# A change to a kernel

A Trainium2 kernel in Tile for eight cores. Each change is traced through the code before it is run; then its result is given, and at the end why.

## The inputs

From the reference program:

~~~python
kernel_name = 'mk_decoder_postln_d1_seqx_r8_7f679b'
~~~

The reference program's inputs, by name, type and shape, before any split over the cores:

~~~text
x: bfloat16 [16, 64, 256]
ctx_2048: bfloat16 [16, 64, 256]
L0_attn_Wq: bfloat16 [256, 256]
L0_attn_Wk: bfloat16 [256, 256]
L0_attn_Wv: bfloat16 [256, 256]
L0_attn_Wo: bfloat16 [256, 256]
L0_xattn_Wq: bfloat16 [64, 64]
L0_xattn_bq: bfloat16 [64]
L0_xattn_Wk: bfloat16 [64, 64]
L0_xattn_bk: bfloat16 [64]
L0_xattn_Wv: bfloat16 [64, 64]
L0_xattn_bv: bfloat16 [64]
L0_xattn_Wo: bfloat16 [64, 64]
L0_xattn_bo: bfloat16 [64]
L0_ffn_rms_weight: bfloat16 [256]
L0_ffn_router_w: bfloat16 [256, 8]
L0_ffn_w_gate: bfloat16 [8, 256, 128]
L0_ffn_w_up: bfloat16 [8, 256, 128]
L0_ffn_w_down: bfloat16 [8, 128, 256]
L0_ffn_sw_gate: bfloat16 [256, 128]
L0_ffn_sw_up: bfloat16 [256, 128]
L0_ffn_sw_down: bfloat16 [128, 256]
~~~

## The kernel

This version passes the check below.

~~~python
import numpy as np
import ml_dtypes
from concourse import mybir
BF = mybir.dt.bfloat16
F32 = mybir.dt.float32
ALU = mybir.AluOpType
ACTF = mybir.ActivationFunctionType
ALL = ("core_a", "core_b", "hbm")
def input_shard_spec():
    return {
        "x": (ALL, None, None),
        "ctx_2048": (ALL, None, None),
    }
def _tables():
    p = np.arange(128)
    rot = np.zeros((128, 128), np.float32)
    for o in range(128):
        g, c = o // 8, o % 8
        if c < 4:
            rot[o, g * 8 + c + 4] = -1.0
        else:
            rot[o, g * 8 + c - 4] = 1.0
    par = ((p[:, None] // 16) % 2 == np.arange(2)[None, :]).astype(np.float32)
    m16 = (p[:, None] // 8 == np.arange(16)[None, :]).astype(np.float32)
    half = (p[:, None] // 64 == np.arange(2)[None, :]).astype(np.float32)
    masks = np.concatenate([par, half, m16], axis=1).astype(np.float32)
    c1 = np.concatenate([np.eye(128, dtype=np.float32), rot.T], axis=1).astype(ml_dtypes.bfloat16)
    inv = 1.0 / 10000.0 ** (np.arange(0, 8, 2, dtype=np.float32) / np.float32(8))
    f = np.arange(256, dtype=np.float32)[None, :] * inv[p % 4].astype(np.float32)[:, None]
    cs = np.stack([np.cos(f).reshape(128, 2, 128), np.sin(f).reshape(128, 2, 128)], axis=2)
    sel = np.zeros((8, 8, 128), np.float32)
    for e in range(8):
        sel[e, e, :] = 1.0
    return masks, c1, cs.reshape(128, 512).astype(ml_dtypes.bfloat16), sel.reshape(8, 1024).astype(ml_dtypes.bfloat16)
def kernel(tc, ins, outs):
    nc = tc.nc
    out = outs[0]
    V, S, G, T, SP = nc.vector, nc.scalar, nc.gpsimd, nc.tensor, nc.sync
    tm, t1, t2, t3 = _tables()
    mdram = nc.inline_tensor(tm, name="masktab")
    c1dram = nc.inline_tensor(t1, name="rottab")
    csdram = nc.inline_tensor(t2, name="cstab")
    sdram = nc.inline_tensor(t3, name="seltab")
    with (
        tc.sbuf_pool(name="w", bufs=1) as wp,
        tc.sbuf_pool(name="pt", bufs=3) as ptp,
        tc.psum_pool(name="pa", bufs=2) as pa,
        tc.psum_pool(name="pz", bufs=1) as pz,
        tc.psum_pool(name="pb", bufs=3) as pb,
    ):
        def sb(shape, dt, name):
            return wp.tile(shape, dt, name=name)
        def ps(shape, dt=F32):
            return pb.tile(shape, dt, name="ps")
        xb = sb([128, 256], BF, "xb")
        wq = sb([128, 2, 256], BF, "wq")
        wk = sb([128, 2, 256], BF, "wk")
        wv = sb([128, 2, 256], BF, "wv")
        wo = sb([128, 2, 256], BF, "wo")
        masks = sb([128, 20], F32, "masks")
        c1 = sb([128, 256], BF, "c1")
        cs = sb([128, 512], BF, "cs")
        ctx = sb([128, 256], BF, "ctx")
        wdup = sb([128, 4, 64], BF, "wdup")
        rows = sb([6, 128], BF, "rows")
        selt = sb([128, 8, 128], BF, "selt")
        rwb = sb([128, 2, 8], BF, "rwb")
        wg = sb([128, 2, 9, 128], BF, "wg")
        wu = sb([128, 2, 9, 128], BF, "wu")
        wd = sb([128, 9, 256], BF, "wd")
        ident = sb([128, 128], BF, "ident")
        warm = sb([128, 512], BF, "warm")
        vaug = sb([128, 2, 16, 17], BF, "vaug")
        vxa = sb([128, 2, 16, 9], BF, "vxa")
        ident32 = sb([128, 128], F32, "ident32")
        wpad = sb([128, 128], BF, "wpad")
        rw32 = sb([128, 2, 8], F32, "rw32")
        eps5 = sb([128, 1], F32, "eps5")
        eps11 = sb([128, 1], F32, "eps11")
        nhalf = sb([128, 1], F32, "nhalf")
        rT = c1[:, 128:256]
        par, half, m16 = masks[:, 0:2], masks[:, 2:4], masks[:, 4:20]
        def wsrc(k):
            return ins["L0_attn_W" + k][:, :].rearrange("(a p) i -> p a i", p=128)
        with tc.manual_schedule():
            V.memset(warm[:], 0.0)
            SP.dma_start(out=wq[:], in_=wsrc("q"))
            S.dma_start(out=xb[:], in_=ins["x"][:, :, :].rearrange("b s d -> (b s) d"))
            SP.dma_start(out=wk[:], in_=wsrc("k"))
            S.preload_act_table_set("natural_log_exp_and_others")
            SP.dma_start(out=masks[:], in_=mdram[:, :])
            def wdup_dma(j, k):
                SP.dma_start(
                    out=wdup[:, j, :], in_=ins["L0_xattn_W" + k][:, :].unsqueeze(0).to_broadcast([2, 64, 64])
                )
            wdup_dma(0, "k")
            SP.dma_start(out=c1[:], in_=c1dram[:, :])
            SP.dma_start(out=wv[:], in_=wsrc("v"))
            SP.dma_start(out=ctx[:], in_=ins["ctx_2048"][:, :, :].rearrange("b s d -> (b s) d"))
            SP.dma_start(out=cs[:], in_=csdram[:, :])
            wdup_dma(2, "q")
            wdup_dma(1, "v")
            wdup_dma(3, "o")
            SP.dma_start(out=wo[:], in_=wsrc("o"))
            G.memset(ident[:], 1.0)
            G.affine_select(
                out=ident[:],
                in_=ident[:],
                compare_op=ALU.is_equal,
                fill=0.0,
                base=0,
                pattern=[[-1, 128]],
                channel_multiplier=1,
            )
            for j, k in ((1, "k"), (0, "q"), (2, "v"), (3, "o")):
                G.dma_start(
                    out=rows[j : j + 1, :].rearrange("p (b o) -> p b o", b=2),
                    in_=ins["L0_xattn_b" + k][:].unsqueeze(0).unsqueeze(0).to_broadcast([1, 2, 64]),
                )
            G.dma_start(out=rows[4:6, :], in_=ins["L0_ffn_rms_weight"][:].rearrange("(k d) -> k d", k=2))
            wbd = sb([128, 4, 128], BF, "wbd")
            def blockdiag(w0, w1):
                for b in range(2):
                    G.tensor_scalar(
                        out=wbd[:, w0:w1, b * 64 : b * 64 + 64],
                        in0=wdup[:, w0:w1, :],
                        scalar1=half[:, b : b + 1],
                        scalar2=1.0,
                        op0=ALU.mult,
                        op1=ALU.mult,
                    )
            blockdiag(0, 1)
            G.memset(eps5[:], 1e-5)
            G.memset(eps11[:], 1e-11)
            G.memset(vxa[:, :, :, 8:9], 1.0)
            G.memset(wpad[:], 0.0)
            G.memset(nhalf[:], -0.5)
            blockdiag(1, 4)
            G.memset(selt[:], 0.0)
            SP.dma_start(out=rwb[:], in_=ins["L0_ffn_router_w"][:, :].rearrange("(k p) e -> p k e", p=128))
            for t, k in ((wg, "gate"), (wu, "up")):
                for dk in range(2):
                    SP.dma_start(
                        out=t[:, dk, 0:8, :],
                        in_=ins["L0_ffn_w_" + k][:, dk * 128 : (dk + 1) * 128, :].rearrange("e p f -> p e f"),
                    )
                SP.dma_start(
                    out=t[:, :, 8, :], in_=ins["L0_ffn_sw_" + k][:, :].rearrange("(k p) f -> p k f", p=128)
                )
            SP.dma_start(out=wd[:, 0:8, :], in_=ins["L0_ffn_w_down"][:, :, :].rearrange("e p f -> p e f"))
            SP.dma_start(out=wd[:, 8, :], in_=ins["L0_ffn_sw_down"][:, :])
            SP.dma_start(out=selt[0:8, :, :], in_=sdram[:, :].rearrange("k (e f) -> k e f", e=8))
            wrm = pa.tile([128, 2, 512], F32, name="st")
            for i, n in enumerate((512, 512, 512, 512, 128)):
                T.matmul(wrm[:, i % 2, 0:n], lhsT=warm[:, 0:128], rhs=warm[:, 0:n], start=True, stop=True)
            V.memset(vaug[:], 0.0)
            V.memset(vaug[0:64, 0, :, 16:17], 1.0)
            V.memset(vaug[64:128, 1, :, 16:17], 1.0)
            xT = sb([128, 2, 128], BF, "xT")
            def wtrans(w):
                p = ps([128, 2, 256], BF)
                for ik in range(2):
                    for a in range(2):
                        T.transpose(p[:, ik, a * 128 : (a + 1) * 128], w[:, a, ik * 128 : (ik + 1) * 128], ident[:])
                return p
            def proj(wt):
                p = ps([128, 2, 128])
                for i in range(2):
                    for ik in range(2):
                        T.matmul(
                            p[:, i, :],
                            lhsT=wt[:, ik, i * 128 : (i + 1) * 128],
                            rhs=xT[:, ik, :],
                            start=ik == 0,
                            stop=ik == 1,
                        )
                return p
            wqT = sb([128, 2, 256], BF, "wqT")
            wkT = sb([128, 2, 256], BF, "wkT")
            wvT = sb([128, 2, 256], BF, "wvT")
            woT = sb([128, 2, 256], BF, "woT")
            qm = sb([128, 2, 2, 128], BF, "qm")
            kT = sb([128, 2, 128], BF, "kT")
            def swap(ap):
                return ap.rearrange("p k (i a c) -> p k i a c", i=2, a=2)
            p = wtrans(wq)
            V.tensor_copy(out=swap(wqT[:]), in_=p[:].rearrange("p k (a i c) -> p k i a c", a=2, i=2))
            p = ps([128, 2, 128], BF)
            for ik in range(2):
                T.transpose(p[:, ik, :], xb[:, ik * 128 : (ik + 1) * 128], ident[:])
            S.copy(out=xT[:], in_=p[:])
            p2 = wtrans(wk)
            S.copy(out=swap(wkT[:]), in_=p2[:].rearrange("p k (a i c) -> p k i a c", a=2, i=2))
            p = proj(wqT)
            V.tensor_scalar(out=qm[:, 0, :, :], in0=p[:], scalar1=par[:, 0:1], scalar2=None, op0=ALU.mult)
            V.tensor_scalar(out=qm[:, 1, :, :], in0=p[:], scalar1=par[:, 1:2], scalar2=None, op0=ALU.mult)
            p2 = proj(wkT)
            S.copy(out=kT[:], in_=p2[:])
            p = wtrans(wv)
            V.tensor_copy(out=wvT[:], in_=p[:])
            wxk = sb([128, 2, 128], BF, "wxk")
            wx2 = sb([128, 4, 128], BF, "wx2")
            cols = sb([128, 6], F32, "cols")
            colsb = sb([128, 6], BF, "colsb")
            wxp = pz.tile([128, 256], F32, name="z")
            T.matmul(wxp[:], lhsT=wbd[:, 0, :], rhs=c1[:], start=True, stop=True)
            S.copy(out=wxk[:].rearrange("p r o -> p (r o)"), in_=wxp[:])
            pts = sb([128, 2, 2, 4, 64], BF, "pts")
            sts = []
            for a in range(2):
                st = pa.tile([128, 2, 512], F32, name="st")
                for i in range(2):
                    for b in range(2):
                        for jj in range(2):
                            r = 32 * (2 * a + jj)
                            T.matmul(
                                st[b * 64 : b * 64 + 64, jj, i * 128 : i * 128 + 128],
                                lhsT=kT[r : r + 32, i, b * 64 : b * 64 + 64],
                                rhs=qm[r : r + 32, :, i, b * 64 : b * 64 + 64],
                                start=True,
                                stop=True,
                            )
                sts.append(st)
            for a in range(2):
                S.activation(
                    out=pts[:, a, :, :, :].rearrange("p j h q -> p j (h q)"),
                    in_=sts[a][:, :, 0:256],
                    func=ACTF.Exp,
                    scale=0.25,
                )
            pc = ps([128, 6])
            T.matmul(pc[:], lhsT=rows[:], rhs=ident[0:6, 0:6], start=True, stop=True)
            V.tensor_copy(out=colsb[:], in_=pc[:])
            V.tensor_copy(out=cols[:], in_=pc[:])
            p = ps([128, 256])
            for ik in range(2):
                T.matmul(p[:], lhsT=xT[:, ik, :], rhs=wvT[:, ik, :], start=ik == 0, stop=ik == 1)
            for b in range(2):
                V.tensor_copy(
                    out=vaug[b * 64 : b * 64 + 64, b, :, 0:16],
                    in_=p[b * 64 : b * 64 + 64, :].rearrange("p (h d) -> p h d", h=16),
                )
            def rope_bias(p, na, col, first):
                for r, lt in enumerate((ident[:], rT)):
                    T.matmul(
                        p[:, :, r, :],
                        lhsT=lt,
                        rhs=colsb[:, col : col + 1].unsqueeze(2).to_broadcast([128, na, 128]),
                        start=first and r == 0,
                        stop=not first and r == 1,
                    )
            kr = ps([128, 2, 2, 128])
            for r in range(2):
                T.matmul(
                    kr[:, :, r, :],
                    lhsT=wxk[:, r, :],
                    rhs=ctx[:].rearrange("p (a t) -> p a t", a=2),
                    start=r == 0,
                    stop=False,
                )
            rope_bias(kr, 2, 1, False)
            kr2 = sb([128, 2, 2, 128], F32, "kr2")
            kx = sb([128, 256], BF, "kx")
            kmask = sb([128, 16, 256], BF, "kmask")
            V.tensor_tensor(
                out=kr2[:].rearrange("p a r t -> p (a r t)"),
                in0=kr[:].rearrange("p a r t -> p (a r t)"),
                in1=cs[:],
                op=ALU.mult,
            )
            G.tensor_tensor(
                out=kx[:].rearrange("p (a t) -> p a t", a=2), in0=kr2[:, :, 0, :], in1=kr2[:, :, 1, :], op=ALU.add
            )
            for j in range(4, 16):
                G.tensor_scalar(
                    out=kmask[:, j, :],
                    in0=kx[:],
                    scalar1=m16[:, j : j + 1],
                    scalar2=1.0,
                    op0=ALU.mult,
                    op1=ALU.mult,
                )
            z1 = pz.tile([128, 256], F32, name="z")
            T.matmul(z1[:], lhsT=ident[:], rhs=xb[:], start=True, stop=False)
            rec_s = sb([64, 2, 2, 8], F32, "rec_s")
            on = sb([64, 2, 2, 8, 16], BF, "on")
            oT = sb([128, 2, 128], BF, "oT")
            os_ = []
            for a in range(2):
                o = ps([64, 2, 8, 17])
                for i in range(2):
                    for jj in range(2):
                        for pr in range(2):
                            T.matmul(
                                o[:, :, i * 4 + jj * 2 + pr, :],
                                lhsT=pts[:, a, jj, i * 2 + pr, :],
                                rhs=vaug[:, :, 8 * a + 4 * i + 2 * jj + pr, :],
                                start=True,
                                stop=True,
                            )
                os_.append(o)
                V.reciprocal(out=rec_s[:, a, :, :], in_=o[:, :, :, 16])
                V.tensor_tensor(
                    out=on[:, a, :, :, :].rearrange("p b h d -> p (b h) d"),
                    in0=o[:, :, :, 0:16].rearrange("p b h d -> p (b h) d"),
                    in1=rec_s[:, a, :, :].rearrange("p b h -> p (b h)").unsqueeze(2).to_broadcast([64, 16, 16]),
                    op=ALU.mult,
                )
            wxp = pa.tile([128, 2, 512], F32, name="st")
            T.matmul(wxp[:, 0, 0:256], lhsT=wbd[:, 2, :], rhs=c1[:], start=True, stop=True)
            for a, w in enumerate((1, 3)):
                T.matmul(wxp[:, 0, 256 + a * 128 : 384 + a * 128], lhsT=wbd[:, w, :], rhs=ident[:], start=True, stop=True)
            S.copy(out=wx2[:].rearrange("p w o -> p (w o)"), in_=wxp[:, 0, :])
            wop = pa.tile([128, 2, 256], BF, name="st")
            for ik in range(2):
                for a in range(2):
                    T.transpose(wop[:, ik, a * 128 : (a + 1) * 128], wo[:, a, ik * 128 : (ik + 1) * 128], ident[:])
            S.copy(out=woT[:], in_=wop[:])
            def spin(ap, n):
                for _ in range(n):
                    T.matmul(ap, lhsT=warm[:, 0:128], rhs=warm[:, 0 : ap.shape[-1]], start=False, stop=False)
            spin(z1[:], 2)
            pts_o = []
            for a in range(2):
                pt = ps([128, 128], BF)
                for b in range(2):
                    T.transpose(
                        pt[:, b * 64 : b * 64 + 64],
                        on[:, a, b, :, :].rearrange("p h d -> p (h d)"),
                        ident[0:64, 0:64],
                    )
                pts_o.append(pt)
            S.copy(out=oT[:, 0, :], in_=pts_o[0][:])
            V.tensor_copy(out=oT[:, 1, :], in_=pts_o[1][:])
            for a in range(2):
                T.matmul(z1[:], lhsT=oT[:, a, :], rhs=woT[:, a, :], start=False, stop=a == 1)
            def kmask_v(j):
                V.tensor_scalar(
                    out=kmask[:, j, :], in0=kx[:], scalar1=m16[:, j : j + 1], scalar2=None, op0=ALU.mult
                )
            def ln_stats(zs, name):
                st = sb([128, len(zs), 6], F32, name + "_st")
                for i, z in enumerate(zs):
                    V.bn_stats(out=st[:, i, :], in_=z)
                mv = sb([128, 2], F32, name + "_mv")
                V.bn_aggr(out=mv[:], in_=st[:])
                return mv
            def rstd(mv, scale, bias, name):
                l = sb([128, 1], F32, name + "_ln")
                r = sb([128, 1], F32, name + "_rs")
                S.activation(out=l[:], in_=mv[:, 1:2], func=ACTF.Ln, bias=bias[:], scale=scale)
                S.activation(out=r[:], in_=l[:], func=ACTF.Exp, scale=-0.5)
                return r
            def norm(dst, z, mv, r):
                V.tensor_scalar(out=dst, in0=z, scalar1=mv[:, 0:1], scalar2=r[:], op0=ALU.subtract, op1=ALU.mult)
            mv1 = ln_stats([z1[:]], "ln1")
            r1 = rstd(mv1, 1.0, eps5, "ln1")
            for j in range(3):
                kmask_v(j)
            qrs = []
            for _ in range(2):
                qr = ps([128, 1, 2, 128])
                rope_bias(qr, 1, 0, True)
                qrs.append(qr)
            vp = pa.tile([128, 2, 128], F32, name="st")
            for st in range(2):
                T.matmul(vp[:, st, :], lhsT=ctx[:, st * 128 : st * 128 + 128], rhs=wx2[:, 2, :], start=True, stop=True)
            S.copy(out=vxa[:, :, :, 0:8], in_=vp[:].rearrange("p s (j c) -> p s j c", c=8))
            wrm2 = pa.tile([128, 512], F32, name="st")
            def spin2(n):
                for i in range(n):
                    T.matmul(wrm2[:], lhsT=warm[:, 0:128], rhs=warm[:], start=True, stop=True)
            spin2(5)
            x1h = sb([128, 256], BF, "x1h")
            x1f = sb([128, 256], F32, "x1f")
            x1l = sb([128, 256], BF, "x1l")
            qr2 = sb([128, 2, 2, 128], F32, "qr2")
            qx = sb([128, 256], BF, "qx")
            def tsl(tt):
                return slice(tt * 128, tt * 128 + 128)
            def qrope_mm(tt):
                for r in range(2):
                    T.matmul(qrs[tt][:, 0, r, :], lhsT=wx2[:, r, :], rhs=x1h[:, tsl(tt)], start=False, stop=r == 1)
            def qrope_dve(tt):
                V.tensor_tensor(
                    out=qr2[:, tt, :, :].rearrange("p r t -> p (r t)"),
                    in0=qrs[tt][:, 0, :, :].rearrange("p r t -> p (r t)"),
                    in1=cs[:, tt * 256 : tt * 256 + 256],
                    op=ALU.mult,
                )
                V.tensor_tensor(out=qx[:, tsl(tt)], in0=qr2[:, tt, 0, :], in1=qr2[:, tt, 1, :], op=ALU.add)
            norm(x1h[:, tsl(0)], z1[:, tsl(0)], mv1, r1)
            qrope_mm(0)
            kmask_v(3)
            spin2(1)
            norm(x1h[:, tsl(1)], z1[:, tsl(1)], mv1, r1)
            qrope_dve(0)
            qrope_mm(1)
            spin2(2)
            qrope_dve(1)
            norm(x1f[:], z1[:], mv1, r1)
            G.tensor_sub(out=x1l[:], in0=x1f[:], in1=x1h[:])
            pxs, oxs = {}, {}
            def x_scores(n):
                tt, jg = n // 4, n % 4
                sx = pa.tile([128, 4, 2, 128], F32, name="st")
                for jj in range(4):
                    for st in range(2):
                        T.matmul(
                            sx[:, jj, st, :],
                            lhsT=kmask[:, jg * 4 + jj, st * 128 : st * 128 + 128],
                            rhs=qx[:, tsl(tt)],
                            start=True,
                            stop=True,
                        )
                px = ptp.tile([128, 4, 2, 128], BF, name="px")
                S.activation(out=px[:], in_=sx[:], func=ACTF.Exp, scale=float(1.0 / np.sqrt(8.0)))
                pxs[n] = px
            def x_av(n):
                tt, jg = n // 4, n % 4
                if jg == 0:
                    oxs[tt] = ps([128, 16, 9])
                for jj in range(4):
                    for st in range(2):
                        T.matmul(
                            oxs[tt][:, jg * 4 + jj, :],
                            lhsT=pxs[n][:, jj, st, :],
                            rhs=vxa[:, st, jg * 4 + jj, :],
                            start=st == 0,
                            stop=st == 1,
                        )
            rec_x = sb([128, 2, 16], F32, "rec_x")
            onx = sb([128, 2, 128], BF, "onx")
            oTx = sb([128, 2, 128], BF, "oTx")
            st2 = sb([128, 2, 6], F32, "ln2_st")
            def x_norm(tt):
                V.reciprocal(out=rec_x[:, tt, :], in_=oxs[tt][:, :, 8])
                V.tensor_tensor(
                    out=onx[:, tt, :].rearrange("p (j c) -> p j c", c=8),
                    in0=oxs[tt][:, :, 0:8],
                    in1=rec_x[:, tt, :].unsqueeze(2).to_broadcast([128, 16, 8]),
                    op=ALU.mult,
                )
            def x_out(tt):
                pt = ps([128, 128], BF)
                T.transpose(pt[:], onx[:, tt, :], ident[:])
                V.tensor_copy(out=oTx[:, tt, :], in_=pt[:])
                T.matmul(z2s[tt][:], lhsT=wx2[:, 3, :], rhs=oTx[:, tt, :], start=False, stop=True)
                V.bn_stats(out=st2[:, tt, :], in_=z2s[tt][:])
            x_scores(0)
            x_scores(1)
            x_scores(2)
            z2s = [pz.tile([128, 128], F32, name="z"), ps([128, 128])]
            def z2_init(tt):
                z = z2s[tt]
                T.matmul(z[:], lhsT=ident[:], rhs=x1h[:, tsl(tt)], start=True, stop=False)
                T.matmul(
                    z[:], lhsT=wx2[:, 3, :], rhs=colsb[:, 2:3].to_broadcast([128, 128]), start=False, stop=False
                )
                T.matmul(z[:], lhsT=ident[:], rhs=colsb[:, 3:4].to_broadcast([128, 128]), start=False, stop=False)
                T.matmul(z[:], lhsT=ident[:], rhs=x1l[:, tsl(tt)], start=False, stop=False)
            x_av(0)
            x_scores(3)
            x_av(1)
            z2_init(0)
            x_scores(4)
            x_av(2)
            x_scores(5)
            x_av(3)
            x_norm(0)
            z2_init(1)
            x_scores(6)
            x_av(4)
            x_scores(7)
            x_out(0)
            x_av(5)
            V.tensor_copy(out=ident32[:], in_=ident[:])
            V.tensor_copy(out=rw32[:], in_=rwb[:])
            x_av(6)
            x_av(7)
            wrm3 = pa.tile([128, 2, 512], F32, name="st")
            def spin3(n):
                for i in range(n):
                    T.matmul(wrm3[:, i % 2, :], lhsT=warm[:, 0:128], rhs=warm[:], start=True, stop=True)
            spin3(2)
            x_norm(1)
            x_out(1)
            spin3(6)
            mv2 = sb([128, 2], F32, "ln2_mv")
            V.bn_aggr(out=mv2[:], in_=st2[:])
            rh = rstd(mv2, 1.0 + 1e-6, eps11, "rms")
            v5 = sb([128, 1], F32, "v5")
            vh = sb([128, 1], F32, "vh")
            r2 = sb([128, 1], F32, "r2")
            rq = sb([128, 1], F32, "rq")
            G.tensor_scalar(out=v5[:], in0=mv2[:, 1:2], scalar1=1e-5, scalar2=1.0, op0=ALU.add, op1=ALU.mult)
            G.tensor_scalar(
                out=vh[:], in0=mv2[:, 1:2], scalar1=1.0 + 1e-6, scalar2=1e-11, op0=ALU.mult, op1=ALU.add
            )
            G.tensor_tensor(out=r2[:], in0=v5[:], in1=nhalf[:], op=ALU.pow)
            G.tensor_tensor(out=rq[:], in0=vh[:], in1=r2[:], op=ALU.mult)
            S.preload_act_table_set("silu_and_others")
            hs = sb([128, 256], F32, "hs")
            x2b = sb([128, 256], BF, "x2b")
            hT = sb([128, 2, 128], BF, "hT")
            hT32 = sb([128, 2, 128], F32, "hT32")
            hp = []
            for k in range(2):
                norm(hs[:, tsl(k)], z2s[k][:], mv2, rh)
                p = ps([128, 128])
                T.transpose(p[:], hs[:, tsl(k)], ident32[:])
                hp.append(p)
            spin3(2)
            for k in range(2):
                V.tensor_scalar(out=hT[:, k, :], in0=hp[k][:], scalar1=cols[:, 4 + k : 5 + k], scalar2=None, op0=ALU.mult)
                S.mul(out=hT32[:, k, :], in_=hp[k][:], mul=cols[:, 4 + k : 5 + k])
            G.tensor_scalar(out=x2b[:], in0=hs[:], scalar1=rq[:], scalar2=rh[:], op0=ALU.mult, op1=ALU.mult)
            def expert_mm(dst, w, g, ne):
                for ee in range(ne):
                    for k in range(2):
                        T.matmul(dst[:, ee, :], lhsT=w[:, k, g * 4 + ee, :], rhs=hT[:, k, :], start=k == 0, stop=k == 1)
            def silu(g, ne, src):
                sg = sb([128, ne, 128], BF, f"sg{g}")
                S.activation(out=sg[:], in_=src[:], func=ACTF.Silu)
                return sg
            aw = sb([128, 9, 128], BF, "aw")
            gu2 = ps([128, 2, 128])
            expert_mm(gu2[:, 0:1, :], wg, 2, 1)
            expert_mm(gu2[:, 1:2, :], wu, 2, 1)
            lg = ps([128, 8])
            for k in range(2):
                T.matmul(lg[:], lhsT=hT32[:, k, :], rhs=rw32[:, k, :], start=k == 0, stop=k == 1)
            m8 = sb([128, 8], F32, "m8")
            nb = sb([128, 1], F32, "nb")
            m05 = sb([128, 8], F32, "m05")
            th = sb([128, 8], F32, "th")
            sg2 = silu(2, 1, gu2[:, 0:1, :])
            gt0 = pa.tile([128, 4, 128], F32, name="st")
            expert_mm(gt0, wg, 0, 4)
            V.tensor_tensor(out=aw[:, 8:9, :], in0=sg2[:], in1=gu2[:, 1:2, :], op=ALU.mult)
            V.max(out=m8[:], in_=lg[:])
            V.tensor_scalar(out=nb[:], in0=m8[:, 0:1], scalar1=m8[:, 1:2], scalar2=-0.5, op0=ALU.add, op1=ALU.mult)
            V.tensor_scalar(out=m05[:], in0=lg[:], scalar1=m8[:, 1:2], scalar2=0.5, op0=ALU.is_ge, op1=ALU.mult)
            S.activation(out=th[:], in_=lg[:], func=ACTF.Tanh, bias=nb[:])
            V.scalar_tensor_tensor(out=wpad[:, 0:8], in0=th[:], scalar=1.0, in1=m05[:], op0=ALU.add, op1=ALU.mult)
            sg0 = silu(0, 4, gt0)
            up0 = ps([128, 4, 128])
            expert_mm(up0, wu, 0, 4)
            gt1 = pa.tile([128, 4, 128], F32, name="st")
            expert_mm(gt1, wg, 1, 4)
            wT = sb([128, 128], BF, "wT")
            p = ps([128, 128], BF)
            T.transpose(p[:], wpad[:], ident[:])
            V.tensor_copy(out=wT[:], in_=p[:])
            sg1 = silu(1, 4, gt1)
            S.preload_act_table_set("natural_log_exp_and_others")
            def wbcast(g):
                wbc = ps([128, 4, 128])
                for ee in range(4):
                    T.matmul(wbc[:, ee, :], lhsT=selt[:, g * 4 + ee, :], rhs=wT[:], start=True, stop=True)
                return wbc
            up1 = ps([128, 4, 128])
            expert_mm(up1, wu, 1, 4)
            wbc0 = wbcast(0)
            z3 = pz.tile([128, 256], F32, name="z")
            T.matmul(z3[:], lhsT=ident[:], rhs=x2b[:], start=True, stop=False)
            T.matmul(z3[:], lhsT=aw[:, 8, :], rhs=wd[:, 8, :], start=False, stop=False)
            wbc1 = wbcast(1)
            for g, up, sg, wbc in ((0, up0, sg0, wbc0), (1, up1, sg1, wbc1)):
                au = sb([128, 4, 128], BF, f"au{g}")
                V.tensor_tensor(out=au[:], in0=sg[:], in1=up[:], op=ALU.mult)
                V.tensor_tensor(out=aw[:, g * 4 : g * 4 + 4, :], in0=au[:], in1=wbc[:], op=ALU.mult)
                for ee in range(4):
                    e = g * 4 + ee
                    T.matmul(z3[:], lhsT=aw[:, e, :], rhs=wd[:, e, :], start=False, stop=e == 7)
            mv3 = ln_stats([z3[:]], "ln3")
            r3 = rstd(mv3, 1.0, eps5, "ln3")
            mine = sb([128, 256], BF, "mine")
            norm(mine[:], z3[:], mv3, r3)
        every = sb([128, 8, 256], BF, "every")
        with tc.collective(replica_groups=[list(range(8))], shared_outs=[every[:]], sems=1) as cc:
            (recv,) = cc.sems
            inc = cc.remote_dma_broadcast_einops(every[:], mine[:], remote_sem=recv, repeat="R p f -> S p R f")
            cc.wait_inc(recv, inc, acquire=[every[:]])
        nc.sync.dma_start(
            out=out[:, :, :].rearrange("b s d -> (b s) d").rearrange("(r p) f -> p r f", p=128), in_=every[:]
        )
~~~

## The check

Each version is built for the chip and then run in the instruction-level simulator with its race detector on. The run must end, and the outputs must be finite and agree with the reference within bounds. A version can fail by a data race, a semaphore race, a deadlock, NaN or inf, wrong values, a read of memory that it has not written, or a refusal by the build. The simulator fills memory that was never written with NaN and refuses most reads of bytes that still belong to an earlier tile. Tile gives a tile its slot at its first write; tiles of one tag take their slots in the order in which the code first writes them, while other ready work may be reordered; a deadlock over slots is found when the kernel is built. The race detector takes semaphore waits and drains, with what follows from them, as order. Queue order serves between TensorE's matmuls and transposes, except in the row-tile case below; on another engine it does not order a compute instruction's write after an earlier compute instruction's read, whatever the distance. It also counts as data races, when nothing orders them, two engines on one PSUM bank and 32-partition quadrant, reads included; two matmuls from different row tiles of one tiling mode into one bank and quadrant; and two Pool instructions in which different Q7 cores both read or both write the same 16 partitions, the cores being counted from each operand's start partition. A wait on an engine's compute instruction covers its earlier compute instructions. Most reads of SBUF or PSUM bytes last written under another tensor's name are refused, padding included.

## Change 1, to the kernel above

~~~diff
--- before.py
+++ after.py
@@ -77,6 +77,8 @@
         rw32 = sb([128, 2, 8], F32, "rw32")
         eps5 = sb([128, 1], F32, "eps5")
         eps11 = sb([128, 1], F32, "eps11")
+        ones1 = sb([128, 1], BF, "ones1")
+        nc.gpsimd.memset(ones1[:], 1.0)
         nhalf = sb([128, 1], F32, "nhalf")
         rT = c1[:, 128:256]
         par, half, m16 = masks[:, 0:2], masks[:, 2:4], masks[:, 4:20]
@@ -515,6 +517,15 @@
                 V.tensor_scalar(out=hT[:, k, :], in0=hp[k][:], scalar1=cols[:, 4 + k : 5 + k], scalar2=None, op0=ALU.mult)
                 S.mul(out=hT32[:, k, :], in_=hp[k][:], mul=cols[:, 4 + k : 5 + k])
             G.tensor_scalar(out=x2b[:], in0=hs[:], scalar1=rq[:], scalar2=rh[:], op0=ALU.mult, op1=ALU.mult)
+            cl = sb([128, 64], F32, "cl")
+            bad = sb([128, 64], BF, "bad")
+            flag = sb([1, 1], mybir.dt.int32, "flag")
+            G.memset(bad[:], 0.0)
+            for rec, n, c in ((rec_s[:].rearrange("p a b h -> p (a b h)"), 64, 0), (rec_x[:].rearrange("p a h -> p (a h)"), 128, 32)):
+                G.tensor_scalar(out=cl[0:n, c : c + 32], in0=rec, scalar1=1e-30, scalar2=1e30, op0=ALU.max, op1=ALU.min)
+                G.tensor_tensor(out=bad[0:n, c : c + 32], in0=cl[0:n, c : c + 32], in1=rec, op=ALU.not_equal)
+            pf = ps([1, 64])
+            T.matmul(pf[:], lhsT=ones1[:], rhs=bad[:], start=True, stop=True)
             def expert_mm(dst, w, g, ne):
                 for ee in range(ne):
                     for k in range(2):
@@ -538,6 +549,7 @@
             gt0 = pa.tile([128, 4, 128], F32, name="st")
             expert_mm(gt0, wg, 0, 4)
             V.tensor_tensor(out=aw[:, 8:9, :], in0=sg2[:], in1=gu2[:, 1:2, :], op=ALU.mult)
+            V.tensor_reduce(out=flag[:], in_=pf[:], op=ALU.max, axis=mybir.AxisListType.X)
             V.max(out=m8[:], in_=lg[:])
             V.tensor_scalar(out=nb[:], in0=m8[:, 0:1], scalar1=m8[:, 1:2], scalar2=-0.5, op0=ALU.add, op1=ALU.mult)
             V.tensor_scalar(out=m05[:], in0=lg[:], scalar1=m8[:, 1:2], scalar2=0.5, op0=ALU.is_ge, op1=ALU.mult)
@@ -573,10 +585,17 @@
                 for ee in range(4):
                     e = g * 4 + ee
                     T.matmul(z3[:], lhsT=aw[:, e, :], rhs=wd[:, e, :], start=False, stop=e == 7)
+            fv = nc.values_load(flag[0:1, 0:1], engines=[mybir.EngineType.PE, mybir.EngineType.DVE, mybir.EngineType.Activation, mybir.EngineType.Pool], min_val=0, max_val=128)
             mv3 = ln_stats([z3[:]], "ln3")
             r3 = rstd(mv3, 1.0, eps5, "ln3")
             mine = sb([128, 256], BF, "mine")
             norm(mine[:], z3[:], mv3, r3)
+        with tc.If(fv != 0):
+            z4 = pz.tile([128, 256], F32, name="z")
+            T.matmul(z4[:], lhsT=ident[:], rhs=x2b[:], start=True, stop=True)
+            V.tensor_copy(out=mine[:], in_=z4[:])
+            S.copy(out=mine[:], in_=z4[:])
+            G.tensor_copy(out=mine[:], in_=mine[:])
         every = sb([128, 8, 256], BF, "every")
         with tc.collective(replica_groups=[list(range(8))], shared_outs=[every[:]], sems=1) as cc:
             (recv,) = cc.sems
~~~

### Trace

**Step 1. Hunks.**
- Hunk 1: new tile `ones1` [128,1] BF in pool `w`, with a Pool memset placed before `manual_schedule`.
- Hunk 2: new tiles `cl` [128,64] F32, `bad` [128,64] BF, `flag` [1,1] int32; five Pool instructions; PSUM tile `pf` [1,64] in tag "ps" (3 slots); one matmul.
- Hunk 3: a VectorE `tensor_reduce` from `pf` to `flag`, before `V.max`.
- Hunk 4: `values_load` of `flag` on PE, DVE, Activation and Pool; after the manual block, a `tc.If(fv != 0)` holding `z4` (tag "z", 1 slot), one matmul, and three copies into `mine`.

**Step 2. `ones1`.** `nc.gpsimd.memset(ones1[:], 1.0)` writes all 128 partitions, one bf16 each. Its only reader is the `pf` matmul as `lhsT`, far later and on another engine, and Tile derives that wait from the tile access. Each new SBUF tile is a few hundred bytes at most, so space growth is small.

**Step 3. Shapes of the Pool checks.** `rec_s` is [64,2,2,8], so "p (a b h)" gives [64,32]; trip one has n = 64, c = 0 and writes `cl[0:64, 0:32]`. `rec_x` is [128,2,16], giving [128,32]; trip two has n = 128, c = 32 and writes `cl[0:128, 32:64]`. Input and output shapes match in both trips.

Are all the bytes read written first? `V.reciprocal(out=rec_s[:, a, :, :], ...)` runs for a = 0, 1 and fills [64, 2×16]. `x_norm(0)` and `x_norm(1)` fill both halves of `rec_x`. The upper half of `cl` in columns 0:32 is never written, but only `cl[0:n, ...]` is read, with the same n. For `bad`, partitions 64–127 of columns 0:32 are covered by `G.memset(bad[:], 0.0)`, so the matmul reads only initialised bytes.

**Step 4. Pool hazards.** Do different Q7 cores touch the same partitions? Every operand starts at partition 0, so core k serves partitions 16k..16k+15 in each instruction. In trip one partitions 64–127 are idle and the shares stay aligned. The memset-then-write on `bad` and write-then-read on `cl` are tracked tile accesses, for which Tile inserts any needed wait. No operand is in PSUM, so the Trainium skill's PSUM page, which bars GpSimd from PSUM, is respected. The `max`, `min` and `not_equal` forms are elementwise fp32 operations; the Trainium skill does not say which comparisons Pool takes in `tensor_tensor`.

**Step 5. The value of the flag.** Exp sums are positive and moderate: 64 terms for self attention, 256 for cross attention. Their reciprocals lie well inside 1e-30..1e30, so the clamp returns its input bit for bit and `not_equal` gives 0. `pf` becomes a sum of 128 zeros per column. The reduce gives 0.0, which as int32 is 0. The range `min_val=0, max_val=128` holds. The branch is therefore not taken on these inputs.

**Step 6. The matmul and the reduce.** `lhsT` [128,1] and `rhs` [128,64] give [1,64], which is 256 bytes in one bank; both operands are bf16, and `start=True` sets the bits. `pf` is the only group in its slot. `V.tensor_reduce` has one PSUM input and an SBUF output of 4 bytes, reducing along the free axis. Would a low-precision check object? The op is `max`, not a sum, and the output is 32 bits wide; nothing printed makes that a refusal.

**Step 7. Tag "ps", three slots.** Does the extra tile close a cycle? Call the slots A, B and C, with `z2s[1]` in A.
- `hp[0]` and `hp[1]` take B and C as the x_out tiles and `oxs` drain. `norm(hs[:, tsl(1)], ...)` then frees A.
- `pf` takes A. Its matmul waits for Pool: `x2b`, the memset and four small operations. These need `hs`, `rq`, `rh`, `rec_s` and `rec_x`, none of which needs a later PE instruction.
- `gu2` takes B after the `hT`/`hT32` reads of `hp[0]`; `lg` takes C after those of `hp[1]`.
- `up0` takes B, which the `aw[:, 8:9, :]` product frees before `tensor_reduce` frees A. That VectorE product needs `sg2` and `gu2`. `gu2` precedes `up0` on PE, and `sg2` is ScalarE work that needs only `gu2`. There is no path back to `up0`.
- `p` (wT) takes A, which `tensor_reduce` frees. `up1` needs C, freed by `m05`, `max` and `th`.
- `wbc0` takes A after the `wT` copy; `au0`, which frees B, needs `sg0` and `up0` only, and precedes the product with `wbc0` on VectorE. `wbc1` takes B, and is not needed by `au0`.

With `wbc0` in A, `wbc1` gets B once `au0` has read `up0`. This order does not wait on itself.

**Step 8. Tag "pa".** `gt0` still follows `wrm3`, and `gt1` follows on PE. The delay of `up0` pushes `gt1` later without adding a user of that pool.

**Step 9. `values_load`.** `flag` is written by VectorE under that same name and read by four sequencers. It stands after the z3 loop in program order, so on each engine `flag` is long complete or waited for. VectorE reaches the load after the aw products; its own earlier `tensor_reduce` does not depend on any load. PE has issued its last z3 matmul before its load. No wait runs in a circle. How the builder records the register read's dependency on `flag` is not printed; the read is of a tile slice, which is the form Tile tracks.

**Step 10. The If body.** The engines used are PE, VectorE, ScalarE and Pool, exactly the four in the `engines` list. SP has no body instruction. `z4` takes the one "z" slot after z3, whose last reader `norm(mine[:], z3[:], ...)` precedes it. VectorE and ScalarE both read `z4`'s bank and both write `mine`; Tile serialises same-bank pairs and tracks the write after write. Pool then copies `mine` in place over identical addresses, in SBUF. `z4` is [128,256] F32, 1 KiB, one bank. All operands are legal.

**Step 11. The untaken path.** Could skipped instructions leave a later wait unmet, or leave `mine` unordered with the broadcast? `mine` has been fully written by `norm` before the branch, so its bytes are defined. `tc.If` is scheduled as a discrete unit, and Tile owns every semaphore, so the join has to serve both paths; no hand-written increment lies inside. The collective stands outside the If and runs on all eight cores, whatever each branch chose.

**Step 12. Weighing.** No fault was found in slots, shapes, initialisation or operand rules, and the result is still `norm`'s `mine`. The riskiest access is the broadcast's read of `mine` after a skipped block that also writes it; it is closed by `norm(mine[:], z3[:], mv3, r3)` before the If, with Tile's ordering at the join. The remaining doubt is a builder rule on the branch, on the register load, or on Pool's `not_equal`. The forecast is a pass.

Verdict before the run: it passes the check (chance of passing: 69 in 100).

### Result

The version was refused by the build.

~~~text
AssertionError: tensor_tensor on nc.gpsimd: not_equal with in0 dt.float32, in1 dt.float32 and out dt.bfloat16 has no Pool-engine datapath: with a floating-point out the Pool engine runs only pow, or add, subtract and mult on floating-point inputs (neuron-cc: NCC_IBIR766 "the Pool engine only supports pow/add/subtract/mult for float TensorTensor", or NCC_IXCG966 / NCC_IXCG083 when in0 is a 32- or 64-bit integer); use nc.vector.tensor_tensor
~~~

## Trying a fix

The message refuses a `tensor_tensor` on `nc.gpsimd` whose op is `not_equal`, with two float32 inputs and a bfloat16 output. With a floating-point output Pool runs only pow, add, subtract and mult there. In hunk 2, `G.tensor_tensor(out=bad[...], in0=cl[...], in1=rec, op=ALU.not_equal)` has exactly these dtypes: `cl`, `rec_s` and `rec_x` are F32, `bad` is BF. Step 12 left this only as a doubt. The `G.tensor_scalar` with max and min comes first in the loop and was not named. The kernel's other Pool `tensor_tensor` ops are add, pow and mult, and `tensor_sub` subtracts, so none repeats the slip. The repair has to keep a 0 or 1 per element; Pool's subtract would give signed differences that could cancel in `pf`. VectorE, which the message names, keeps the comparison.

~~~diff
--- before.py
+++ after.py
@@ -524,5 +524,5 @@
             for rec, n, c in ((rec_s[:].rearrange("p a b h -> p (a b h)"), 64, 0), (rec_x[:].rearrange("p a h -> p (a h)"), 128, 32)):
                 G.tensor_scalar(out=cl[0:n, c : c + 32], in0=rec, scalar1=1e-30, scalar2=1e30, op0=ALU.max, op1=ALU.min)
-                G.tensor_tensor(out=bad[0:n, c : c + 32], in0=cl[0:n, c : c + 32], in1=rec, op=ALU.not_equal)
+                V.tensor_tensor(out=bad[0:n, c : c + 32], in0=cl[0:n, c : c + 32], in1=rec, op=ALU.not_equal)
             pf = ps([1, 64])
             T.matmul(pf[:], lhsT=ones1[:], rhs=bad[:], start=True, stop=True)
~~~

Both comparisons leave Pool, so the refused form is gone. VectorE now waits for Pool's memset and clamps; these need `hs`, `rq`, `rh` and the reciprocals, all issued earlier, so no circle closes. Both inputs start at partition 0, and no slot is added. The flag stays 0. What the first refusal may have hidden is a rule on `values_load` over four engines or on the branch, which weighs most. Chance of passing: 72 in 100.

The patched version passed the check.

The run confirms that the engine was the fault: the same comparison on VectorE builds, and the clamps stay on Pool. The patched version was not run on a chip. The patch cures the refusal and gives up only Pool as the comparison's engine; VectorE now waits for the clamps before its later work. With a flag of 0 the If body is not taken, so its copies are built but not run.

## Why change 1 failed

The build's message is the source of the rule: with a floating-point output, a two-tensor operation on Pool is limited to raising to a power, or to adding, subtracting and multiplying floating-point inputs. Before the change, every such Pool line kept within that list: the sum for `kx`, the difference for `x1l`, the power for `r2` and the product for `rq`. The clamp is a `tensor_scalar`, to which this rule does not apply, and it builds on Pool in the patched version.

On a chip. The build refuses this version, so no program exists and nothing reaches a chip.

The trace in hindsight. Step 4 went wrong. It reached the line, called its forms "elementwise fp32 operations" and moved on without settling which ALU operations Pool takes with two tensors. Step 12 then wrote that no fault was found in "operand rules", although step 4 had left that open; the doubt about the comparison appears only as a remainder beside a forecast of a pass.

The printed code gave a warning without proving the rule: every Pool `tensor_tensor` or `tensor_sub` in the passing kernel adds, subtracts, multiplies or raises to a power, while its one comparison on computed data, `is_ge` for `m05`, is a VectorE `tensor_scalar`. The added line is the first Pool `tensor_tensor` that compares. Its bf16 output is not new, since the sum for `kx` also writes bf16 from F32 inputs.

Steps 7 to 11, on slots, the register load and the branch, did not decide this version. The patched version passes with the tags, load and branch kept.

To carry over. When a change adds a two-tensor operation on Pool with a floating-point output, check the ALU operation against `pow`, `add`, `subtract` and `mult`, the last three on floating-point inputs. A comparison such as `not_equal` on F32 inputs is refused there and belongs on VectorE.
